# Reordering of the ScalarE and VectorE work inside one iteration of the attention and routing software pipeline

A Trainium2 kernel in raw Bass, reviewed for correctness before it was run.

## The reference

~~~python
import numpy as np
import jax
import jax.numpy as jnp
def _softmax(x, axis=-1):
    return jax.nn.softmax(x, axis=axis)
def _gelu(x):
    return jax.nn.gelu(x, approximate=True)
def _silu(x):
    return jax.nn.silu(x)
def _sigmoid(x):
    return jax.nn.sigmoid(x)
def _layernorm(x, axis=-1, eps=1e-05):
    m = jnp.mean(x, axis=axis, keepdims=True)
    v = jnp.var(x, axis=axis, keepdims=True)
    return (x - m) / jnp.sqrt(v + eps)
def _scatter_add(tgt, idx, src, axis=0):
    return tgt.at[idx].add(src)
def _segment_sum(src, seg, n):
    return jax.ops.segment_sum(src, seg, n)
kernel_name = 'mk_early_fusion_d1_tok_img768_r4_755968'
def setup_inputs(seed: int=0):
    np.random.seed(seed)
    _w = jnp.asarray
    def _rec_inputs():
        import jax
        import jax.numpy as jnp
        _rk = jax.random.key(seed)
        x = -0.000222058 + 0.999998 * jax.random.normal(jax.random.fold_in(_rk, 1), (32, 64, 64, 3), jnp.float32)
        txt = -0.00015822 + 0.554492 * jax.random.normal(jax.random.fold_in(_rk, 2), (32, 32, 192), jnp.float32)
        return (x, txt)
    x, txt = _rec_inputs()
    def _L0_tok_setup():
        import jax, jax.numpy as jnp
        import numpy as np
        PATCH = 16
        def _extract_patches(x, p):
            B, H, W, C = x.shape
            x = x.reshape(B, H // p, p, W // p, p, C)
            x = x.transpose(0, 1, 3, 2, 4, 5)
            return x.reshape(B, H // p * (W // p), p * p * C)
        key = jax.random.key(seed)
        k1, k2, k3 = jax.random.split(key, 3)
        B, H, W, C = (128, 64, 64, 3)
        patch_dim = PATCH * PATCH * C
        hidden = 192
        n_patches = H // PATCH * (W // PATCH)
        x = jax.random.normal(k1, (B, H, W, C), dtype=jnp.float32)
        Wp = jax.random.normal(k2, (patch_dim, hidden), dtype=jnp.float32) * 0.02
        b = jnp.zeros((hidden,), dtype=jnp.float32)
        pos_emb = jax.random.normal(k3, (n_patches, hidden), dtype=jnp.float32) * 0.02
        return {'x': x, 'W': Wp, 'b': b, 'pos_emb': pos_emb}
    _L0_tok_all = _L0_tok_setup()
    _L0_tok_in = {k: v for k, v in _L0_tok_all.items() if k in ('W', 'b', 'pos_emb')}
    del _L0_tok_all
    def _L0_attn_setup():
        import jax, jax.numpy as jnp
        import numpy as np
        ROPE_THETA = 10000.0
        def rope(x):
            B, S, D = x.shape
            half = D // 2
            inv_freq = 1.0 / ROPE_THETA ** (jnp.arange(half, dtype=jnp.float32) * 2.0 / D)
            ang = jnp.arange(S, dtype=jnp.float32)[:, None] * inv_freq[None, :]
            cos, sin = (jnp.cos(ang), jnp.sin(ang))
            x1, x2 = (x[..., 0::2], x[..., 1::2])
            r1 = x1 * cos - x2 * sin
            r2 = x1 * sin + x2 * cos
            return jnp.stack([r1, r2], axis=-1).reshape(B, S, D)
        key = jax.random.key(seed)
        ks = jax.random.split(key, 9)
        B, S, D = (4, 512, 192)
        w = 0.02
        return {'X': jax.random.normal(ks[0], (B, S, D), dtype=jnp.float32), 'Wq': jax.random.normal(ks[1], (D, D), dtype=jnp.float32) * w, 'bq': jnp.zeros((D,), dtype=jnp.float32), 'Wk': jax.random.normal(ks[2], (D, D), dtype=jnp.float32) * w, 'bk': jnp.zeros((D,), dtype=jnp.float32), 'Wv': jax.random.normal(ks[3], (D, D), dtype=jnp.float32) * w, 'bv': jnp.zeros((D,), dtype=jnp.float32), 'Wo': jax.random.normal(ks[4], (D, D), dtype=jnp.float32) * w, 'bo': jnp.zeros((D,), dtype=jnp.float32)}
    _L0_attn_all = _L0_attn_setup()
    _L0_attn_in = {k: v for k, v in _L0_attn_all.items() if k in ('Wq', 'bq', 'Wk', 'bk', 'Wv', 'bv', 'Wo', 'bo')}
    del _L0_attn_all
    def _L0_ffn_setup():
        import jax, jax.numpy as jnp
        import numpy as np
        import math
        B, S, D = (4, 1024, 192)
        E = 8
        TOP_K = 2
        H = 512
        CAP_F = 1.25
        EPS = 1e-06
        ALPHA = 1.0
        key = jax.random.key(seed)
        k0, k1, k2, k3 = jax.random.split(key, 4)
        x = jax.random.normal(k0, (B, S, D), jnp.float32)
        gate_w = jax.random.normal(k1, (E, D), jnp.float32) * 0.02
        w13 = jax.random.normal(k2, (E, 2 * H, D), jnp.float32) * 0.02
        w2 = jax.random.normal(k3, (E, D, H), jnp.float32) * 0.02
        norm_w = jnp.ones((E, D), jnp.float32)
        return {'x': x, 'gate_w': gate_w, 'w13': w13, 'w2': w2, 'norm_w': norm_w}
    _L0_ffn_all = _L0_ffn_setup()
    _L0_ffn_in = {k: v for k, v in _L0_ffn_all.items() if k in ('gate_w', 'w13', 'w2', 'norm_w')}
    del _L0_ffn_all
    return {'x': x, 'txt': txt, 'L0_tok_W': _L0_tok_in['W'], 'L0_tok_b': _L0_tok_in['b'], 'L0_tok_pos_emb': _L0_tok_in['pos_emb'], 'L0_attn_Wq': _L0_attn_in['Wq'], 'L0_attn_bq': _L0_attn_in['bq'], 'L0_attn_Wk': _L0_attn_in['Wk'], 'L0_attn_bk': _L0_attn_in['bk'], 'L0_attn_Wv': _L0_attn_in['Wv'], 'L0_attn_bv': _L0_attn_in['bv'], 'L0_attn_Wo': _L0_attn_in['Wo'], 'L0_attn_bo': _L0_attn_in['bo'], 'L0_ffn_gate_w': _L0_ffn_in['gate_w'], 'L0_ffn_w13': _L0_ffn_in['w13'], 'L0_ffn_w2': _L0_ffn_in['w2'], 'L0_ffn_norm_w': _L0_ffn_in['norm_w']}
def reference(x, txt, L0_tok_W, L0_tok_b, L0_tok_pos_emb, L0_attn_Wq, L0_attn_bq, L0_attn_Wk, L0_attn_bk, L0_attn_Wv, L0_attn_bv, L0_attn_Wo, L0_attn_bo, L0_ffn_gate_w, L0_ffn_w13, L0_ffn_w2, L0_ffn_norm_w):
    import jax
    import jax.numpy as jnp
    def _L0_tok_ref(x, W, b, pos_emb):
        import jax, jax.numpy as jnp
        import numpy as np
        PATCH = 16
        def _extract_patches(x, p):
            B, H, W, C = x.shape
            x = x.reshape(B, H // p, p, W // p, p, C)
            x = x.transpose(0, 1, 3, 2, 4, 5)
            return x.reshape(B, H // p * (W // p), p * p * C)
        patches = _extract_patches(x, PATCH)
        proj = jnp.einsum('bnd,dh->bnh', patches, W) + b
        return proj + pos_emb[None, :, :]
    def _L0_attn_ref(X, Wq, bq, Wk, bk, Wv, bv, Wo, bo):
        import jax, jax.numpy as jnp
        import numpy as np
        ROPE_THETA = 10000.0
        def rope(x):
            B, S, D = x.shape
            half = D // 2
            inv_freq = 1.0 / ROPE_THETA ** (jnp.arange(half, dtype=jnp.float32) * 2.0 / D)
            ang = jnp.arange(S, dtype=jnp.float32)[:, None] * inv_freq[None, :]
            cos, sin = (jnp.cos(ang), jnp.sin(ang))
            x1, x2 = (x[..., 0::2], x[..., 1::2])
            r1 = x1 * cos - x2 * sin
            r2 = x1 * sin + x2 * cos
            return jnp.stack([r1, r2], axis=-1).reshape(B, S, D)
        NUM_HEADS = 12
        B, S, D = X.shape
        hd = D // NUM_HEADS
        q = rope(X @ Wq + bq)
        k = rope(X @ Wk + bk)
        v = X @ Wv + bv
        qh = q.reshape(B, S, NUM_HEADS, hd)
        kh = k.reshape(B, S, NUM_HEADS, hd)
        vh = v.reshape(B, S, NUM_HEADS, hd)
        scores = jnp.einsum('bqhd,bkhd->bhqk', qh, kh) / jnp.sqrt(jnp.float32(hd))
        causal = jnp.tril(jnp.ones((S, S), dtype=bool))
        scores = jnp.where(causal[None, None, :, :], scores, -jnp.inf)
        weights = jax.nn.softmax(scores, axis=-1)
        out = jnp.einsum('bhqk,bkhd->bqhd', weights, vh).reshape(B, S, D)
        return out @ Wo + bo
    def _L0_ffn_ref(x, gate_w, w13, w2, norm_w):
        import jax, jax.numpy as jnp
        import numpy as np
        import math
        B, S, D = (4, 1024, 192)
        E = 8
        TOP_K = 2
        H = 512
        CAP_F = 1.25
        EPS = 1e-06
        ALPHA = 1.0
        Bx, Sx, Dx = x.shape
        N = Bx * Sx
        cap = int(math.ceil(CAP_F * TOP_K * N / E))
        xf = x.reshape(N, Dx)
        logits = xf.astype(jnp.float32) @ gate_w.T
        probs = jax.nn.softmax(logits, axis=-1)
        top_p, top_i = jax.lax.top_k(probs, TOP_K)
        w = top_p / jnp.sum(top_p, axis=-1, keepdims=True)
        flat_e = top_i.reshape(-1)
        onehot = jax.nn.one_hot(flat_e, E, dtype=jnp.int32)
        pos = jnp.take_along_axis(jnp.cumsum(onehot, axis=0) - 1, flat_e[:, None], axis=1)[:, 0]
        keep = pos < cap
        didx = flat_e * cap + jnp.minimum(pos, cap - 1)
        safe = jnp.where(keep, didx, E * cap)
        x_rep = jnp.repeat(xf, TOP_K, axis=0)
        buf = jnp.zeros((E * cap + 1, Dx), x.dtype).at[safe].set(x_rep)
        buf = buf[:-1].reshape(E, cap, Dx)
        z = 2.0 * buf
        z = z * jax.lax.rsqrt(jnp.mean(z * z, axis=-1, keepdims=True) + EPS)
        z = z * norm_w[:, None, :]
        gu = jnp.einsum('ecd,ehd->ech', z, w13)
        g, u = jnp.split(gu, 2, axis=-1)
        y = buf + ALPHA * jnp.einsum('ech,edh->ecd', jax.nn.silu(g) * u, w2)
        y_tok = y.reshape(E * cap, Dx)[didx]
        cw = (w.reshape(-1) * keep.astype(w.dtype)).astype(x.dtype)
        out = (cw[:, None] * y_tok).reshape(N, TOP_K, Dx).sum(axis=1)
        return out.reshape(Bx, Sx, Dx)
    h = _L0_tok_ref(x, L0_tok_W, L0_tok_b, L0_tok_pos_emb)
    h = jnp.concatenate([h, txt], axis=1)
    h = h + _L0_attn_ref(_layernorm(h, axis=-1), L0_attn_Wq, L0_attn_bq, L0_attn_Wk, L0_attn_bk, L0_attn_Wv, L0_attn_bv, L0_attn_Wo, L0_attn_bo)
    h = h + _L0_ffn_ref(_layernorm(h, axis=-1), L0_ffn_gate_w, L0_ffn_w13, L0_ffn_w2, L0_ffn_norm_w)
    return h
_drawn_inputs = setup_inputs
def setup_inputs(seed=0):
    import zlib
    import numpy as np
    out = dict(_drawn_inputs(seed))
    spreads = {'L0_tok_b': (0.0, 0.1),
     'L0_attn_bq': (0.0, 0.8),
     'L0_attn_bk': (0.0, 0.8),
     'L0_attn_bv': (0.0, 0.1),
     'L0_attn_bo': (0.0, 0.1),
     'L0_ffn_norm_w': (1.0, 0.6)}
    factors = {'L0_attn_Wq': 8.0, 'L0_attn_Wk': 8.0, 'L0_ffn_w13': 6.339, 'L0_ffn_w2': 6.264}
    for name, (base, spread) in spreads.items():
        noise = np.random.default_rng([zlib.crc32(name.encode()), seed]).standard_normal(out[name].shape)
        drawn = base * np.exp(spread * noise) if base else spread * noise
        out[name] = jnp.asarray(drawn.astype(out[name].dtype))
    for name, factor in factors.items():
        out[name] = (out[name] * factor).astype(out[name].dtype)
    return out
~~~

## The kernel before

This version passed the check below.

Parts that the change does not touch are left out, as marked.

~~~python
from contextlib import ExitStack
import numpy as np
import concourse.bass as bass
from concourse import mybir
F32 = mybir.dt.float32
BF16 = mybir.dt.bfloat16
U32 = mybir.dt.uint32
ALU = mybir.AluOpType
ACT = mybir.ActivationFunctionType
AX = mybir.AxisListType
P = 128
B, IMG, PATCH, CH = 32, 64, 16, 3
NPATCH = (IMG // PATCH) ** 2
PDIM = PATCH * PATCH * CH
PK = PDIM // P
NTXT = 32
S = NPATCH + NTXT
D = 192
D0, D1 = P, D - P
HEADS, HD = 12, 16
HG = HEADS // 4
NT = B // 2
HALF = 64
N = B * S
E, H = 8, 512
MH = H // P
CAP = -(-5 * 2 * N // (4 * E))
CC, CR = 4, CAP // 4
ROW = D + E + 2
W_COL, ID_COL, RMS_COL = D, D + E, D + E + 1
SPP = E * CAP // P
FAR = 1.0e5
LN_EPS, RMS_EPS = 1e-5, 1e-6
assert CAP == 480 and N == 1536
def shape_constants():
# ... lines 36 to 51 left out
    c["mask"] = np.tile(mask, (1, HEADS))
    live = np.zeros(P, bool)
    live[:S] = live[HALF:HALF + S] = True
    experts = np.tile(np.arange(E, dtype=np.float32), (P, 1))
# ... lines 56 to 73 left out
SMALL = SPARE0 + SPP
PEEL = 6
STEPS = {"B": 1, "C": 1, "R1": 3, "R2": 8}
def build(nc, patches, txt, posb, tokb, tokw, wqkv, wo, gate, w13, w2, normw,
          rope, mask, small, order, ident, out):
    slots = nc.dram_tensor("slots", (E * CAP, ROW), F32, kind="Internal").ap()
    fused = nc.dram_tensor("patch_tokens", (B * NPATCH, D), F32, kind="Internal").ap()
    with ExitStack() as ctx:
        def sb(name, shape, dt=F32):
            return ctx.enter_context(nc.sbuf_tensor(name, shape, dt))
        def sem(name):
            return ctx.enter_context(nc.semaphore(name))
# ... lines 86 to 167 left out
        bank = [ctx.enter_context(nc.psum_tensor(f"bank{i}", [P, 512], F32)) for i in range(8)]
# ... lines 169 to 191 left out
        s_hots = sem("hots_ready"); s_pos = sem("positions"); s_slot = sem("slot_ready")
        s_disp = sem("slots_written"); sR1 = sem("vector_step_R1")
        sR2 = sem("vector_step_R2"); s_rowx = sem("row_x_ready")
        s_w = [sem("expert_weights_even"), sem("expert_weights_odd")]; s_nw = sem("norm_w_in")
        s_zs = [sem("slots_in_even"), sem("slots_in_odd")]
# ... lines 197 to 213 left out
        def _(sp):
# ... lines 215 to 222 left out
            for two in range(2):
                at = two * HALF + NPATCH
                sp.dma_start(h_all[at:at + NTXT, :, :], tx[two]).then_inc(s_txt, 16)
            sp.dma_start(rope_sb[:, :, :], rope.rearrange("p (a b) -> p a b", a=2)).then_inc(s_const, 16)
            sp.dma_start(mask_sb[:, :, :], mask.rearrange("p (a b) -> p a b", a=HEADS)).then_inc(s_const, 16)
            sp.dma_start(small_sb[:, :], small).then_inc(s_const, 16)
            sp.dma_start(orderf_sb[:, :], order).then_inc(s_const, 16)
            sp.dma_start(wqkv0_sb[:, :], wqkv[0:P, :]).then_inc(s_wqkv, 16)
# ... lines 231 to 239 left out
            for two in range(2):
                sp.dma_start(h_all[two * HALF:two * HALF + NPATCH, :, :], fu[two]).then_inc(s_ptok_in, 16)
            sp.wait_ge(s_zero, 1)
            sp.dma_start(out[N:N + CAP, :].rearrange("(c p) d -> p c d", p=CR),
                         zero_sb[0:CR, 0:CC, 0:D]).then_inc(s_h_out, 16)
            sp.dma_start(nw0_sb[:, :], normw[0:P, :]).then_inc(s_nw, 16)
            sp.dma_start(nw1_sb[:, :], normw[P:D, :]).then_inc(s_nw, 16)
            def load_weights(e, par):
                sp.dma_start(w13a_sb[:, par, :], w13[bass.ds(e * D, P), :]).then_inc(s_w[par], 16)
                sp.dma_start(w13b_sb[:, par, :], w13[bass.ds(e * D + P, D1), :]).then_inc(s_w[par], 16)
                sp.dma_start(w2_sb[:, par, :, :],
                             w2[bass.ds(e * H, H), :].rearrange("(m p) d -> p m d", p=P)).then_inc(s_w[par], 16)
            def load_slots(e, par):
                sp.dma_start(zs[:, par, :, :],
                             slots[bass.ds(e * CAP, CAP), :].rearrange("(c p) r -> p c r", p=CR)).then_inc(s_zs[par], 16)
            load_weights(0, 0)
            load_weights(1, 1)
            sp.wait_ge(s_x2, NT)
            ho = out[0:N, :].rearrange("(b s) d -> b s d", s=S).rearrange("(t two) s d -> two s t d", two=2)
            for two in range(2):
                sp.dma_start(ho[two], h_all[two * HALF:two * HALF + S, :, :]).then_inc(s_h_out, 16)
            sp.wait_ge(s_disp, 32 * NT + 16)
            load_slots(0, 0)
            load_slots(1, 1)
# ... lines 264 to 272 left out
        def _(pe):
# ... lines 274 to 282 left out
            pe.wait_ge(s_wo, 64)
            pe.wait_ge(s_ones, 1)
            pe.wait_ge(s_ptok, 4)
            def iteration(i, half, i0, quad, a, b, c, d, m, r1, r2):
                par = quad % 2
                if a:
                    pe.wait_ge(s_xn, i + 1)
# ... lines 290 to 320 left out
                if a:
                    pe.wait_ge(s_xT, i + 1)
                    x0 = xT0[:, :, :, :].rearrange("p a b c -> p (a b c)")
                    x1 = xT1[:, :, :, :].rearrange("p a b c -> p (a b c)")
                    pe.matmul(bank[4][:, 0:2 * D], x0[:, HALF:3 * HALF], wqkv0_sb[:, 0:2 * D], start=True, stop=False)
                    pe.matmul(bank[4][:, 0:2 * D], x1[:, HALF:3 * HALF], wqkv1_sb[:, 0:2 * D], start=False, stop=True)
                    if i0 >= 1:
                        pe.wait_ge(s_v, 4 * i)
                    for two in range(2):
                        o = bank[5][:, two * D:(two + 1) * D]
                        pe.matmul(o, x0[:, two * P:(two + 1) * P], wqkv0_sb[:, 2 * D:3 * D], start=True, stop=False)
                        mm = pe.matmul(o, x1[:, two * P:(two + 1) * P], wqkv1_sb[:, 2 * D:3 * D], start=False, stop=True)
                    mm.then_inc(s_qkv, 1)
                if d:
                    pe.wait_ge(s_x2, i - 2)
                    if i0 >= 4:
                        pe.wait_ge(s_lg, i - 3)
                    if i0 >= 6 and not par:
                        pe.wait_ge(sR2, STEPS["R2"] * (half - 3) + 2)
                    pe.transpose(bank[7][:, 0:P], x2[:, 1 - par, 0:D0], ident_sb[:, :])
                    pe.transpose(bank[7][0:D1, P:2 * P], x2[:, 1 - par, D0:D], ident_sb[:, :]).then_inc(s_x2t, 1)
                if b:
                    pe.wait_ge(s_exp, i)
# ... lines 344 to 359 left out
                if d:
                    pe.wait_ge(s_x2T, i - 2)
                elif r1:
                    pe.wait_ge(s_lg, i - 3)
                if r1:
                    pe.wait_ge(s_hots, half - 1)
                    p0 = 2 * P
                    pe.matmul(bank[7][:, p0:p0 + E], order_sb[:, 0:P], hots[:, 0, :], start=True, stop=True)
                    pe.matmul(bank[7][:, p0 + E:p0 + 2 * E], order_sb[:, 0:P], hots[:, 1, :], start=True, stop=False)
                    pe.matmul(bank[7][:, p0 + E:p0 + 2 * E], order_sb[:, P:2 * P], hots[:, 0, :], start=False, stop=True)
                    pe.matmul(bank[7][:, p0 + 2 * E:p0 + 3 * E], order_sb[:, P:2 * P], hots[:, 0, :], start=True, stop=False)
                    pe.matmul(bank[7][:, p0 + 2 * E:p0 + 3 * E], order_sb[:, P:2 * P], hots[:, 1, :],
                              start=False, stop=True).then_inc(s_pos, 1)
                if d:
                    pe.matmul(bank[7][:, 0:E], x2T0[:, :], gate_sb[:, 0, :], start=True, stop=False)
                    pe.matmul(bank[7][:, 0:E], x2T1[:, :], gate_sb[0:D1, 1, :], start=False, stop=True).then_inc(s_gate, 1)
                if c:
                    pe.wait_ge(s_oT, i - 1)
                    pe.matmul(bank[6][:, 0:D], oT0[:, :], wo0_sb[:, :], start=True, stop=False)
                    pe.matmul(bank[6][:, 0:D], oT1[:, :], wo1_sb[:, :], start=False, stop=True).then_inc(s_proj, 1)
            pipeline(pe, iteration)
            def turn(e, par):
# ... lines 382 to 386 left out
            def expert(e, e0, par, more):
                pe.wait_ge(s_w[par], 24 * (e - par) + 48)
                pe.wait_ge(s_z, 2 * (e + 1))
                for m in range(MH):
# ... lines 391 to 393 left out
                    for r in range(2):
                        cols = slice(r * H + m * P, r * H + (m + 1) * P)
                        pe.matmul(bank[q + r][:, 0:CAP], w13a_sb[:, par, cols], z0[:, par, :], start=True, stop=False)
                        mm = pe.matmul(bank[q + r][:, 0:CAP], w13b_sb[:, par, cols], z1[:, par, :], start=False, stop=True)
                    mm.then_inc(s_up, 1)
                if more:
# ... lines 400 to 407 left out
                                       start=(m == 0), stop=(m == MH - 1))
                    if c % 2 == 1:
                        mm.then_inc(s_down, 1)
            turn(0, 0)
            expert(0, 0, 0, True)
            expert(1, 1, 1, True)
            with pe.Fori(1, E // 2 - 1) as pair:
                expert(pair * 2, 2, 0, True)
                expert(pair * 2 + 1, 3, 1, True)
            expert(E - 2, E - 2, 0, True)
            expert(E - 1, E - 1, 1, False)
        @block.scalar
        def _(act):
            act.wait_ge(s_ones, 1)
            def iteration(i, half, i0, quad, a, b, c, d, m, r1, r2):
                par = quad % 2
                if a:
                    act.wait_ge(s_xt, i + 1)
                    if i0 >= 1:
                        act.wait_ge(s_qkv, i)
                    for n, xT, at in ((P, xT0, 0), (D1, xT1, P)):
                        turned = bank[4][0:n, at:at + P].rearrange("p (a c) -> p a c", a=2)
                        ins = act.copy(xT[0:n, :, :, :], turned.unsqueeze(2).to_broadcast([n, 2, 2, HALF]))
                    ins.then_inc(s_xT, 1)
                if d:
                    act.wait_ge(s_x2, i - 2)
                    if i0 >= 5:
                        act.wait_ge(s_ms, i - 4)
                    act.activation(squares[:, :], x2[:, 1 - par, :], ACT.Square, scale=D ** -0.5,
                                   accum_out=ssq[:, 1 - par:2 - par]).then_inc(s_ssq, 1)
                    if i0 >= 6:
                        act.wait_ge(s_disp, 32 * (i - 6) + 16)
                    act.copy(rows[:, (quad + 1) % 4, 0:D],
                             x2[:, 1 - par, :]).then_inc(s_rowx, 1)
                if r1:
                    act.wait_ge(s_diff, half - 1)
                    if i0 >= 6:
                        act.wait_ge(sR2, STEPS["R2"] * (half - 2))
                    act.activation(ratio[:, :], gapd[:, :], ACT.Exp).then_inc(s_ratio, 1)
                if b:
                    act.wait_ge(s_sh, i)
                    if i0 >= 2:
                        act.wait_ge(s_pt, 2 * (i - 1))
                    act.activation(pr[:, :, 0:S], sm[:, :].rearrange("p (h k) -> p h k", k=S), ACT.Exp).then_inc(s_exp, 1)
                if a:
                    act.wait_ge(s_qkv, i + 1)
                    if i0 >= 2:
                        act.wait_ge(s_pv, i - 1)
                    for two in range(2):
                        for odd in range(2):
                            lo = odd * HALF
                            act.copy(vbd[lo:lo + HALF, par, two, :, odd, 0:HD],
                                     bank[5][lo:lo + HALF, two * D:(two + 1) * D].rearrange(
                                         "p (a b d) -> p a b d", b=2, d=HD)[:, :, odd, :]).then_inc(s_v, 1)
                if b:
                    for r in range(2):
                        act.wait_ge(s_pt, 2 * (i - 1) + r + 1)
                        if r == 0 and i0 >= 3:
                            act.wait_ge(s_pv, i - 2)
                        act.copy(pT[:, 1 - par, 3 * r:3 * r + 3, :].rearrange("p a b -> p (a b)"),
                                 bank[r][:, 0:3 * P]).then_inc(s_pT, 1)
                if d:
                    act.wait_ge(s_x2t, i - 2)
                    if i0 >= 4:
                        act.wait_ge(s_gate, i - 3)
                    act.copy(x2T0[:, :], bank[7][:, 0:P])
                    act.copy(x2T1[:, :], bank[7][0:D1, P:2 * P]).then_inc(s_x2T, 1)
                if c:
                    act.wait_ge(s_ot, i - 1)
                    if i0 >= 3:
                        act.wait_ge(s_proj, i - 2)
                    act.copy(oT0[:, :], bank[6][:, 0:P])
                    act.copy(oT1[0:D1, :], bank[6][0:D1, P:2 * P]).then_inc(s_oT, 1)
                if a:
                    act.wait_ge(s_qkt, 2 * i + 1)
                    if i0 >= 2:
                        act.wait_ge(s_sc, i - 1)
                    act.copy(qT[:, par, :, :].rearrange("p a b -> p (a b)"), bank[2][:, 0:3 * P]).then_inc(s_qkT, 1)
                    act.wait_ge(s_qkt, 2 * i + 2)
                    for j in range(4):
                        rows_k = bank[3][32 * j:32 * j + 32, 0:3 * P].rearrange("p (g two k) -> p two g k", g=HG, two=2)
                        act.copy(kbd[32 * j:32 * j + 32, par, :, :, j, :], rows_k[:, :, :, 0:S]).then_inc(s_qkT, 1)
            pipeline(act, iteration)
            def prepare(e, e0, par):
                act.wait_ge(s_zt, e + 1)
                if e0 >= 2:
                    act.wait_ge(s_up, MH * (e - 1))
                idx = e
                act.mul(z0[:, par, :], bank[4][:, 0:CAP], nw0_sb[:, bass.ds(idx, 1)]).then_inc(s_z, 1)
                act.mul(z1[:, par, :], bank[5][0:D1, 0:CAP], nw1_sb[:, bass.ds(idx, 1)]).then_inc(s_z, 1)
            def expert(e, e0, par, more):
                for m in range(MH):
                    act.wait_ge(s_up, MH * e + m + 1)
                    if e0 >= 1 or m >= 2:
                        act.wait_ge(s_hT, MH * e + m - 1)
                    act.activation(sg[:, m % 2, :], bank[2 * (m % 2)][:, 0:CAP], ACT.Silu).then_inc(s_silu, 1)
                if more:
                    prepare(e + 1, e0 + 1, 1 - par)
                for c in range(CC):
                    act.wait_ge(s_yx, 2 * e + c // 2 + 1)
                    if e0 >= 1 and c == 0:
                        act.wait_ge(s_add, 64 * e)
                    act.mul(yw[:, c, :], yx[:, c, :], zs[:, par, c, bass.ds(e + W_COL, 1)]).then_inc(s_yw, 1)
            act.wait_ge(s_nw, 32)
            prepare(0, 0, 0)
# ... lines 513 to 517 left out
            expert(E - 2, E - 2, 0, True)
            expert(E - 1, E - 1, 1, False)
        @block.vector
        def _(dve):
# ... lines 522 to 527 left out
            dve.memset(pr[:, :, :], 0.0)
            dve.memset(count[:, :], 0.0)
            dve.memset(vbd[:, :, :, :, :, :], 0.0).then_inc(s_pre, 1)
            dve.wait_ge(s_pre, 2)
            dve.memset(vbd[0:HALF, :, :, :, 0, HD:HD + 1], 1.0)
            dve.memset(vbd[HALF:P, :, :, :, 1, HD:HD + 1], 1.0).then_inc(s_ones, 1)
            dve.wait_ge(s_posb, 32)
            dve.tensor_tensor(posb_sb[:, :], posb_sb[:, :], tokb_sb[:, :], ALU.add).then_inc(s_posum, 1)
            dve.wait_ge(s_posum, 1)
            for g in range(4):
                dve.wait_ge(s_pe_tok, g + 1)
                dve.tensor_tensor(ptok_sb[:, g, :], bank[g][:, 0:D], posb_sb[:, :], ALU.add).then_inc(s_ptok, 1)
            dve.wait_ge(s_const, 16 * 5)
            dve.tensor_copy(zero_sb[:, :, ID_COL], small_sb[:, SPARE0:SPARE0 + SPP]).then_inc(s_zero, 1)
            dve.tensor_copy(order_sb[:, :], orderf_sb[:, :]).then_inc(s_order, 1)
            dve.wait_ge(s_gaps, 1)
            dve.wait_ge(s_txt, 32)
            dve.wait_ge(s_ptok_in, 32)
            for t in range(NT):
                ins = dve.bn_stats(stats[:, t, :], h_all[:, t, :])
            ins.then_inc(s_pre, 1)
            dve.wait_ge(s_pre, 3)
            for t in range(NT):
                ins = dve.bn_aggr(mv[:, t, :], stats[:, t, :])
            ins.then_inc(s_pre, 1)
            dve.wait_ge(s_pre, 4)
            dve.tensor_scalar(ve1[:, :], mv[:, :, 1], LN_EPS, None, ALU.add).then_inc(s_stat, 1)
            dve.wait_ge(s_rstd1, 1)
            def norm1(t, t0):
                if t0 >= 1:
                    dve.wait_ge(s_xt, t)
                dve.tensor_scalar(xn[:, :], h_all[:, bass.ds(t, 1), :].rearrange("p a d -> p (a d)"),
                                  mv[:, bass.ds(t, 1), 0], rstd1[:, bass.ds(t, 1)],
                                  ALU.subtract, ALU.mult).then_inc(s_xn, 1)
            def steps(sem_, name, t):
                k = [0]
                def link(ins, wait=True):
                    k[0] += 1
                    ins.then_inc(sem_, 1)
                    if wait:
                        dve.wait_ge(sem_, STEPS[name] * t + k[0])
                def done():
                    assert k[0] == STEPS[name], (name, k[0])
                return link, done
            norm1(0, 0)
            def iteration(i, half, i0, quad, a, b, c, d, m, r1, r2):
                par = quad % 2
                if d:
                    dve.wait_ge(s_rstd2, i - 2)
                    if i0 >= 5:
                        dve.wait_ge(s_rowx, i - 4)
                        dve.wait_ge(s_x2t, i - 4)
                    dve.tensor_scalar(x2[:, 1 - par, :], h_all[:, bass.ds(i - 3, 1), :].rearrange("p a d -> p (a d)"),
                                      mv2[:, 0:1], rstd2[:, :], ALU.subtract, ALU.mult).then_inc(s_x2, 1)
                if m:
                    q = par
                    dve.wait_ge(s_gate, i - 3)
                    dve.tensor_copy(lg[:, :], bank[7][:, 0:E]).then_inc(s_lg, 1)
                    dve.wait_ge(s_ones, 1)
                    dve.wait_ge(s_lg, i - 3)
                    dve.max(top[:, q, :], lg[:, :]).then_inc(s_top, 1)
                    dve.wait_ge(s_ones, 1)
                    dve.wait_ge(s_top, i - 3)
                    dve.max_index(choice[:, q, :], top[:, q, :], lg[:, :]).then_inc(s_choice, 1)
                    dve.wait_ge(s_choice, i - 3)
                    dve.tensor_copy(chosen[:, 2 * q:2 * q + 2], choice[:, q, 0:2]).then_inc(s_chosen, 1)
                    if r1:
                        dve.wait_ge(s_chosen, i - 3)
                if r1:
                    link, done = steps(sR1, "R1", half - 2)
                    dve.tensor_tensor(gapd[:, :], top[:, :, 1], top[:, :, 0], ALU.subtract).then_inc(s_diff, 1)
                    ex = small_sb[:, EXP0:EXP0 + E].unsqueeze(1).to_broadcast([P, 4, E])
                    link(dve.tensor_tensor(hot[:, :, :, :].rearrange("p a b e -> p (a b) e"), ex,
                                           chosen[:, :].unsqueeze(2).to_broadcast([P, 4, E]), ALU.is_equal))
                    dve.tensor_tensor(hots[:, :, :], hot[:, :, 0, :], hot[:, :, 1, :], ALU.add).then_inc(s_hots, 1)
                    link(dve.tensor_scalar(base[:, :], chosen[:, :], float(CAP), small_sb[:, GAP0:GAP0 + 1],
                                           ALU.mult, ALU.add), wait=False)
                    link(dve.tensor_copy(over[:, :], chosen[:, :]), wait=False)
                    done()
                if r2:
                    link, done = steps(sR2, "R2", half - 3)
                    dve.wait_ge(s_pos, half - 2)
                    p0 = 2 * P
                    link(dve.tensor_tensor(pos[:, :, :], bank[7][:, p0:p0 + 2 * E].rearrange("p (a e) -> p a e", a=2),
                                           count[:, :].unsqueeze(1).to_broadcast([P, 2, E]), ALU.add))
                    link(dve.tensor_tensor(count[:, :], bank[7][:, p0 + 2 * E:p0 + 3 * E], count[:, :], ALU.add), wait=False)
                    dve.tensor_tensor(posk[:, :, :, :], hot[:, :, :, :],
                                      pos[:, :, :].unsqueeze(2).to_broadcast([P, 2, 2, E]), ALU.mult)
                    dve.wait_ge(s_ratio, half - 2)
                    link(dve.tensor_scalar(total[:, :], ratio[:, :], 1.0, None, ALU.add))
                    link(dve.tensor_reduce(pk[:, :], posk[:, :, :, :].rearrange("p a b e -> p (a b) e"), AX.X, ALU.add),
                         wait=False)
                    link(dve.reciprocal(wts[:, :, 0], total[:, :]))
                    link(dve.tensor_tensor(base[:, :], base[:, :], pk[:, :], ALU.add), wait=False)
                    dve.tensor_tensor(wts[:, :, 1], wts[:, :, 0], ratio[:, :], ALU.mult)
                    link(dve.tensor_scalar(over[:, :], pk[:, :], float(CAP), FAR, ALU.is_ge, ALU.mult))
                    if i0 >= 6:
                        dve.wait_ge(s_disp, 64 * (half - 3) + 16)
                    dve.tensor_tensor(slot[:, :],
                                      over[:, :], base[:, :], ALU.add)
                    link(dve.tensor_tensor(wk[:, :, :, :], hot[:, :, :, :],
                                           wts[:, :, :].unsqueeze(3).to_broadcast([P, 2, 2, E]), ALU.mult))
                    dve.tensor_tensor(rows[:, (quad + 2) % 4:(quad + 2) % 4 + 2, W_COL:W_COL + E], wk[:, :, 0, :], wk[:, :, 1, :],
                                      ALU.add).then_inc(s_slot, 1)
                    done()
                if b:
                    link, done = steps(sB, "B", i - 1)
                    dve.wait_ge(s_sc, i)
                    if i0 >= 2:
                        dve.wait_ge(s_exp, i - 1)
                    dve.tensor_tensor(sm[:, 0:8 * S], bank[0][:, 0:8 * S],
                                      mask_sb[:, 0:8, :].rearrange("p a b -> p (a b)"), ALU.add)
                    dve.tensor_tensor(sm[:, 8 * S:12 * S], bank[1][:, 0:4 * S],
                                      mask_sb[:, 8:12, :].rearrange("p a b -> p (a b)"), ALU.add).then_inc(s_scread, 1)
                    dve.wait_ge(s_scread, i)
                    sm3 = sm[:, :].rearrange("p (h k) -> p h k", k=S)
                    link(dve.tensor_reduce(mx[:, :], sm3, AX.X, ALU.max))
                    dve.tensor_tensor(sm3, sm3, mx[:, :].unsqueeze(2).to_broadcast([P, HEADS, S]),
                                      ALU.subtract).then_inc(s_sh, 1)
                    done()
                if a:
                    dve.wait_ge(s_qkv, i + 1)
                    if i0 >= 1:
                        dve.wait_ge(s_qk, i)
                    q2 = bank[4][:, 0:2 * D]
                    dve.tensor_tensor(rc[:, :], q2, rope_sb[:, 0, :], ALU.mult)
                    pairs = q2.rearrange("p (n two) -> p n two", two=2)
                    rs2 = rs[:, :].rearrange("p (n two) -> p n two", two=2)
                    sn2 = rope_sb[:, 1, :].rearrange("p (n two) -> p n two", two=2)
                    dve.tensor_tensor(rs2[:, :, 0], pairs[:, :, 1], sn2[:, :, 0], ALU.mult)
                    dve.tensor_tensor(rs2[:, :, 1], pairs[:, :, 0], sn2[:, :, 1], ALU.mult).then_inc(s_rope, 1)
                if c:
                    link, done = steps(sC, "C", i - 2)
                    dve.wait_ge(s_pv, i - 1)
                    o4 = bank[6][:, 0:HEADS * (HD + 1)].rearrange("p (h d) -> p h d", h=HEADS)
                    link(dve.reciprocal(rden[:, :], o4[:, :, HD]))
                    if i0 >= 3:
                        dve.wait_ge(s_ot, i - 2)
                    dve.tensor_tensor(att[:, :].rearrange("p (h d) -> p h d", h=HEADS), o4[:, :, 0:HD],
                                      rden[:, :].unsqueeze(2).to_broadcast([P, HEADS, HD]),
                                      ALU.mult).then_inc(s_att, 1)
                if a and i0 + 1 < NT:
                    norm1(i + 1, i0 + 1)
                if c:
                    dve.wait_ge(s_proj, i - 1)
                    ht = h_all[:, bass.ds(i - 2, 1), :].rearrange("p a d -> p (a d)")
                    dve.tensor_tensor(ht, bank[6][:, 0:D], ht, ALU.add).then_inc(s_res, 1)
                    dve.wait_ge(s_ones, 1)
                    dve.wait_ge(s_res, i - 1)
                    dve.bn_stats(st2[:, :], ht).then_inc(s_st2, 1)
                    dve.wait_ge(s_ones, 1)
                    dve.wait_ge(s_st2, i - 1)
                    dve.bn_aggr(mv2[:, :], st2[:, :]).then_inc(s_mv2, 1)
                    dve.wait_ge(s_mv2, i - 1)
                    if i0 >= 3:
                        dve.wait_ge(s_rstd2, i - 2)
                    dve.tensor_scalar(ve2[:, :], mv2[:, 1:2], LN_EPS, None, ALU.add).then_inc(s_var2, 1)
                    done()
            pipeline(dve, iteration)
            def scale(e, e0, par):
                dve.wait_ge(s_zs[par], 8 * (e - par) + 16)
                if e0 >= 1:
                    dve.wait_ge(s_zt, e)
                if e0 >= 2:
                    dve.wait_ge(s_add, 64 * (e - 1))
                dve.tensor_copy(tok[:, par, :], zs[:, par, :, ID_COL]).then_inc(s_tok, 1)
                for c in range(CC):
                    dve.tensor_scalar(zn[:, c, :], zs[:, par, c, 0:D], zs[:, par, c, RMS_COL:RMS_COL + 1],
                                      None, ALU.mult).then_inc(s_zn, 1)
            def expert(e, e0, par, more):
                if more:
                    scale(e + 1, e0 + 1, 1 - par)
                for m in range(MH):
                    dve.wait_ge(s_silu, MH * e + m + 1)
                    if e0 >= 1 and m == 0:
                        dve.wait_ge(s_down, 2 * e)
                    dve.tensor_tensor(hT[:, m, :], sg[:, m % 2, :], bank[2 * (m % 2) + 1][:, 0:CAP],
                                      ALU.mult).then_inc(s_hT, 1)
                for r in range(2):
                    dve.wait_ge(s_down, 2 * e + r + 1)
                    if e0 >= 1 and r == 0:
                        dve.wait_ge(s_yw, CC * e)
                    dve.tensor_tensor(yx[:, 2 * r:2 * r + 2, :],
                                      bank[6 + r][0:CR, 0:2 * D].rearrange("p (a d) -> p a d", a=2),
                                      zs[:, par, 2 * r:2 * r + 2, 0:D], ALU.add).then_inc(s_yx, 1)
            scale(0, 0, 0)
            expert(0, 0, 0, True)
            expert(1, 1, 1, True)
# ... lines 716 to 718 left out
            expert(E - 2, E - 2, 0, True)
            expert(E - 1, E - 1, 1, False)
        @block.gpsimd
        def _(pool):
            pool.memset(h_all[32:64, :, :], 0.0)
            pool.memset(h_all[96:P, :, :], 0.0).then_inc(s_gaps, 1)
            pool.wait_ge(s_zero, 1)
            pool.dma_start(slots.rearrange("(p r) c -> p r c", p=P), zero_sb[:, :, :]).then_inc(s_disp, 16)
            pool.wait_ge(s_const, 16 * 5)
            pool.wait_ge(s_stat, 1)
            pool.tensor_tensor(rstd1[:, :], ve1[:, :], small_sb[:, POW0:POW0 + NT], ALU.pow).then_inc(s_rstd1, 1)
            def iteration(i, half, i0, quad, a, b, c, d, m, r1, r2):
                par = quad % 2
                if d:
                    q = 1 - par
                    pool.wait_ge(s_ssq, i - 2)
                    pool.tensor_tensor(ms[:, q:q + 1], ssq[:, q:q + 1], small_sb[:, EPS0:EPS0 + 1],
                                       ALU.add).then_inc(s_ms, 1)
                    pool.wait_ge(s_ms, i - 2)
                    if i0 >= 6:
                        pool.wait_ge(s_disp, 32 * (i - 6) + 16)
                        pool.wait_ge(s_ms, i - 2)
                    r = (quad + 1) % 4
                    pool.tensor_copy(rows[:, r, ID_COL:ID_COL + 1], small_sb[:, bass.ds(i + (IDS0 - 3), 1)])
                    pool.tensor_tensor(rows[:, r, RMS_COL:RMS_COL + 1], ms[:, q:q + 1],
                                       small_sb[:, POW0:POW0 + 1], ALU.pow).then_inc(s_rms, 1)
                if a:
                    pool.wait_ge(s_rope, i + 1)
                    if i0 >= 1:
                        pool.wait_ge(s_qkt, 2 * i)
                    if i0 == PEEL:
                        pool.wait_ge(s_hots, half - 2)
                        pool.wait_ge(s_rowx, i - 5)
                    pool.tensor_tensor(qk[:, :, :, 0:HD].rearrange("p a h d -> p (a h) d"),
                                       rc[:, :].rearrange("p (h d) -> p h d", d=HD),
                                       rs[:, :].rearrange("p (h d) -> p h d", d=HD), ALU.add).then_inc(s_qk, 1)
                if i0 == PEEL:
                    pool.wait_ge(s_disp, 16)
                for t, q in ([(i - 6, par)] if i0 >= 6 else []) + ([(i - 5, 1)] if i0 == NT + 4 else []):
                    pool.wait_ge(s_ones, 1)
                    pool.wait_ge(s_slot, half - 2)
                    pool.wait_ge(s_rms, t + 1)
                    pool.wait_ge(s_rowx, t + 1)
                    for k in range(2):
                        pool.indirect_dma_start(
                            out=slots, out_offset=bass.IndirectOffsetOnAxis(
                                ap=slot[:, 2 * q + k:2 * q + k + 1], axis=0),
                            in_=rows[:, (quad + 2 + (q - par)) % 4, :], in_offset=None,
                            bounds_check=E * CAP - 1, oob_is_err=False).then_inc(s_disp, 16)
                if c:
                    pool.wait_ge(s_var2, i - 1)
                    if i0 >= 3:
                        pool.wait_ge(s_x2, i - 2)
                    pool.tensor_tensor(rstd2[:, :], ve2[:, :], small_sb[:, POW0:POW0 + 1],
                                       ALU.pow).then_inc(s_rstd2, 1)
            pipeline(pool, iteration)
            pool.wait_ge(s_h_out, 48)
            for e in range(E):
# ... lines 777 to 779 left out
                for c in range(CC):
                    pool.wait_ge(s_yw, CC * e + c + 1)
                    pool.indirect_dma_start(
                        out=out, out_offset=bass.IndirectOffsetOnAxis(ap=tok[:, e % 2, c:c + 1], axis=0),
                        in_=yw[:, c, :], in_offset=None,
                        bounds_check=N + CAP - 1, oob_is_err=True, compute_op=ALU.add).then_inc(s_add, 16)
            pool.wait_ge(s_add, 64 * E)
_INS = ["patches", "txt", "posb", "tokb", "tokw", "wqkv", "wo", "gate", "w13", "w2", "normw",
        "rope", "mask", "small", "order", "ident"]
def kernel(x, txt, L0_tok_W, L0_tok_b, L0_tok_pos_emb, L0_attn_Wq, L0_attn_bq, L0_attn_Wk, L0_attn_bk,
# ... lines 790 to 793 left out
    g = IMG // PATCH
    a = {k: np.asarray(v) for k, v in locals().copy().items() if isinstance(v, np.ndarray) or hasattr(v, "dtype")}
    flat = a["x"].reshape(B, g, PATCH, g, PATCH, CH).transpose(2, 4, 5, 0, 1, 3).reshape(PK, P, B * NPATCH)
    arrays = {
        "patches": flat.transpose(1, 0, 2),
        "txt": a["txt"],
        "posb": np.tile(a["L0_tok_pos_emb"], (P // NPATCH, 1)),
        "tokb": np.tile(a["L0_tok_b"][None, :], (P, 1)),
        "tokw": a["L0_tok_W"].reshape(PK, P, D).transpose(1, 0, 2),
        "wqkv": np.concatenate([
            np.concatenate([a["L0_attn_Wq"], a["L0_attn_Wk"], a["L0_attn_Wv"]], axis=1),
            np.concatenate([a["L0_attn_bq"], a["L0_attn_bk"], a["L0_attn_bv"]])[None, :]], axis=0),
        "wo": np.concatenate([a["L0_attn_Wo"], a["L0_attn_bo"][None, :]], axis=0),
        "gate": a["L0_ffn_gate_w"].T,
        "w13": a["L0_ffn_w13"].transpose(0, 2, 1).reshape(E * D, 2 * H),
# ... lines 809 to 811 left out
    }
    nc = bacc.Bacc("TRN2", target_bir_lowering=False, num_devices=1)
    feeds, args = {}, []
    for name in _INS:
        arr = np.ascontiguousarray(arrays[name])
        feeds[f"in_{name}"] = arr
        args.append(nc.dram_tensor(f"in_{name}", arr.shape, mybir.dt.from_np(arr.dtype), kind="ExternalInput").ap())
    args.append(nc.dram_tensor("out_rows", (N + CAP, D), F32, kind="ExternalOutput").ap())
# ... lines 820 to 823 left out
~~~

## The change

The change shortens the critical path of each pipeline iteration by putting the attention softmax first on ScalarE and VectorE and pushing second-layernorm and routing work later. Only the reads that free PSUM bank 7 stay at the top of the VectorE iteration: the logits copy, and the position and count adds. The rest of top-2 selection, the one-hot step and the slot computation run after the attention normalisation and `norm1`. On ScalarE the square, row copy and gap exponential move behind the softmax and V copies.

~~~diff
--- before.py
+++ after.py
@@ -428,23 +428,8 @@
                     for n, xT, at in ((P, xT0, 0), (D1, xT1, P)):
                         turned = bank[4][0:n, at:at + P].rearrange("p (a c) -> p a c", a=2)
                         ins = act.copy(xT[0:n, :, :, :], turned.unsqueeze(2).to_broadcast([n, 2, 2, HALF]))
                     ins.then_inc(s_xT, 1)
-                if d:
-                    act.wait_ge(s_x2, i - 2)
-                    if i0 >= 5:
-                        act.wait_ge(s_ms, i - 4)
-                    act.activation(squares[:, :], x2[:, 1 - par, :], ACT.Square, scale=D ** -0.5,
-                                   accum_out=ssq[:, 1 - par:2 - par]).then_inc(s_ssq, 1)
-                    if i0 >= 6:
-                        act.wait_ge(s_disp, 32 * (i - 6) + 16)
-                    act.copy(rows[:, (quad + 1) % 4, 0:D],
-                             x2[:, 1 - par, :]).then_inc(s_rowx, 1)
-                if r1:
-                    act.wait_ge(s_diff, half - 1)
-                    if i0 >= 6:
-                        act.wait_ge(sR2, STEPS["R2"] * (half - 2))
-                    act.activation(ratio[:, :], gapd[:, :], ACT.Exp).then_inc(s_ratio, 1)
                 if b:
                     act.wait_ge(s_sh, i)
                     if i0 >= 2:
                         act.wait_ge(s_pt, 2 * (i - 1))
@@ -458,8 +443,18 @@
                             lo = odd * HALF
                             act.copy(vbd[lo:lo + HALF, par, two, :, odd, 0:HD],
                                      bank[5][lo:lo + HALF, two * D:(two + 1) * D].rearrange(
                                          "p (a b d) -> p a b d", b=2, d=HD)[:, :, odd, :]).then_inc(s_v, 1)
+                if d:
+                    act.wait_ge(s_x2, i - 2)
+                    if i0 >= 5:
+                        act.wait_ge(s_ms, i - 4)
+                    act.activation(squares[:, :], x2[:, 1 - par, :], ACT.Square, scale=D ** -0.5,
+                                   accum_out=ssq[:, 1 - par:2 - par]).then_inc(s_ssq, 1)
+                    if i0 >= 6:
+                        act.wait_ge(s_disp, 32 * (i - 6) + 16)
+                    act.copy(rows[:, (quad + 1) % 4, 0:D],
+                             x2[:, 1 - par, :]).then_inc(s_rowx, 1)
                 if b:
                     for r in range(2):
                         act.wait_ge(s_pt, 2 * (i - 1) + r + 1)
                         if r == 0 and i0 >= 3:
@@ -477,8 +472,13 @@
                     if i0 >= 3:
                         act.wait_ge(s_proj, i - 2)
                     act.copy(oT0[:, :], bank[6][:, 0:P])
                     act.copy(oT1[0:D1, :], bank[6][0:D1, P:2 * P]).then_inc(s_oT, 1)
+                if r1:
+                    act.wait_ge(s_diff, half - 1)
+                    if i0 >= 6:
+                        act.wait_ge(sR2, STEPS["R2"] * (half - 2))
+                    act.activation(ratio[:, :], gapd[:, :], ACT.Exp).then_inc(s_ratio, 1)
                 if a:
                     act.wait_ge(s_qkt, 2 * i + 1)
                     if i0 >= 2:
                         act.wait_ge(s_sc, i - 1)
@@ -571,66 +571,19 @@
                 return link, done
             norm1(0, 0)
             def iteration(i, half, i0, quad, a, b, c, d, m, r1, r2):
                 par = quad % 2
-                if d:
-                    dve.wait_ge(s_rstd2, i - 2)
-                    if i0 >= 5:
-                        dve.wait_ge(s_rowx, i - 4)
-                        dve.wait_ge(s_x2t, i - 4)
-                    dve.tensor_scalar(x2[:, 1 - par, :], h_all[:, bass.ds(i - 3, 1), :].rearrange("p a d -> p (a d)"),
-                                      mv2[:, 0:1], rstd2[:, :], ALU.subtract, ALU.mult).then_inc(s_x2, 1)
                 if m:
-                    q = par
                     dve.wait_ge(s_gate, i - 3)
                     dve.tensor_copy(lg[:, :], bank[7][:, 0:E]).then_inc(s_lg, 1)
-                    dve.wait_ge(s_ones, 1)
-                    dve.wait_ge(s_lg, i - 3)
-                    dve.max(top[:, q, :], lg[:, :]).then_inc(s_top, 1)
-                    dve.wait_ge(s_ones, 1)
-                    dve.wait_ge(s_top, i - 3)
-                    dve.max_index(choice[:, q, :], top[:, q, :], lg[:, :]).then_inc(s_choice, 1)
-                    dve.wait_ge(s_choice, i - 3)
-                    dve.tensor_copy(chosen[:, 2 * q:2 * q + 2], choice[:, q, 0:2]).then_inc(s_chosen, 1)
-                    if r1:
-                        dve.wait_ge(s_chosen, i - 3)
-                if r1:
-                    link, done = steps(sR1, "R1", half - 2)
-                    dve.tensor_tensor(gapd[:, :], top[:, :, 1], top[:, :, 0], ALU.subtract).then_inc(s_diff, 1)
-                    ex = small_sb[:, EXP0:EXP0 + E].unsqueeze(1).to_broadcast([P, 4, E])
-                    link(dve.tensor_tensor(hot[:, :, :, :].rearrange("p a b e -> p (a b) e"), ex,
-                                           chosen[:, :].unsqueeze(2).to_broadcast([P, 4, E]), ALU.is_equal))
-                    dve.tensor_tensor(hots[:, :, :], hot[:, :, 0, :], hot[:, :, 1, :], ALU.add).then_inc(s_hots, 1)
-                    link(dve.tensor_scalar(base[:, :], chosen[:, :], float(CAP), small_sb[:, GAP0:GAP0 + 1],
-                                           ALU.mult, ALU.add), wait=False)
-                    link(dve.tensor_copy(over[:, :], chosen[:, :]), wait=False)
-                    done()
                 if r2:
-                    link, done = steps(sR2, "R2", half - 3)
+                    link_r2, done_r2 = steps(sR2, "R2", half - 3)
                     dve.wait_ge(s_pos, half - 2)
                     p0 = 2 * P
-                    link(dve.tensor_tensor(pos[:, :, :], bank[7][:, p0:p0 + 2 * E].rearrange("p (a e) -> p a e", a=2),
-                                           count[:, :].unsqueeze(1).to_broadcast([P, 2, E]), ALU.add))
-                    link(dve.tensor_tensor(count[:, :], bank[7][:, p0 + 2 * E:p0 + 3 * E], count[:, :], ALU.add), wait=False)
-                    dve.tensor_tensor(posk[:, :, :, :], hot[:, :, :, :],
-                                      pos[:, :, :].unsqueeze(2).to_broadcast([P, 2, 2, E]), ALU.mult)
-                    dve.wait_ge(s_ratio, half - 2)
-                    link(dve.tensor_scalar(total[:, :], ratio[:, :], 1.0, None, ALU.add))
-                    link(dve.tensor_reduce(pk[:, :], posk[:, :, :, :].rearrange("p a b e -> p (a b) e"), AX.X, ALU.add),
-                         wait=False)
-                    link(dve.reciprocal(wts[:, :, 0], total[:, :]))
-                    link(dve.tensor_tensor(base[:, :], base[:, :], pk[:, :], ALU.add), wait=False)
-                    dve.tensor_tensor(wts[:, :, 1], wts[:, :, 0], ratio[:, :], ALU.mult)
-                    link(dve.tensor_scalar(over[:, :], pk[:, :], float(CAP), FAR, ALU.is_ge, ALU.mult))
-                    if i0 >= 6:
-                        dve.wait_ge(s_disp, 64 * (half - 3) + 16)
-                    dve.tensor_tensor(slot[:, :],
-                                      over[:, :], base[:, :], ALU.add)
-                    link(dve.tensor_tensor(wk[:, :, :, :], hot[:, :, :, :],
-                                           wts[:, :, :].unsqueeze(3).to_broadcast([P, 2, 2, E]), ALU.mult))
-                    dve.tensor_tensor(rows[:, (quad + 2) % 4:(quad + 2) % 4 + 2, W_COL:W_COL + E], wk[:, :, 0, :], wk[:, :, 1, :],
-                                      ALU.add).then_inc(s_slot, 1)
-                    done()
+                    link_r2(dve.tensor_tensor(pos[:, :, :], bank[7][:, p0:p0 + 2 * E].rearrange("p (a e) -> p a e", a=2),
+                                              count[:, :].unsqueeze(1).to_broadcast([P, 2, E]), ALU.add))
+                    link_r2(dve.tensor_tensor(count[:, :], bank[7][:, p0 + 2 * E:p0 + 3 * E], count[:, :], ALU.add),
+                            wait=False)
                 if b:
                     link, done = steps(sB, "B", i - 1)
                     dve.wait_ge(s_sc, i)
                     if i0 >= 2:
@@ -644,8 +597,15 @@
                     link(dve.tensor_reduce(mx[:, :], sm3, AX.X, ALU.max))
                     dve.tensor_tensor(sm3, sm3, mx[:, :].unsqueeze(2).to_broadcast([P, HEADS, S]),
                                       ALU.subtract).then_inc(s_sh, 1)
                     done()
+                if d:
+                    dve.wait_ge(s_rstd2, i - 2)
+                    if i0 >= 5:
+                        dve.wait_ge(s_rowx, i - 4)
+                        dve.wait_ge(s_x2t, i - 4)
+                    dve.tensor_scalar(x2[:, 1 - par, :], h_all[:, bass.ds(i - 3, 1), :].rearrange("p a d -> p (a d)"),
+                                      mv2[:, 0:1], rstd2[:, :], ALU.subtract, ALU.mult).then_inc(s_x2, 1)
                 if a:
                     dve.wait_ge(s_qkv, i + 1)
                     if i0 >= 1:
                         dve.wait_ge(s_qk, i)
@@ -667,8 +627,53 @@
                                       rden[:, :].unsqueeze(2).to_broadcast([P, HEADS, HD]),
                                       ALU.mult).then_inc(s_att, 1)
                 if a and i0 + 1 < NT:
                     norm1(i + 1, i0 + 1)
+                if m:
+                    q = par
+                    dve.wait_ge(s_ones, 1)
+                    dve.wait_ge(s_lg, i - 3)
+                    dve.max(top[:, q, :], lg[:, :]).then_inc(s_top, 1)
+                    dve.wait_ge(s_ones, 1)
+                    dve.wait_ge(s_top, i - 3)
+                    dve.max_index(choice[:, q, :], top[:, q, :], lg[:, :]).then_inc(s_choice, 1)
+                    dve.wait_ge(s_choice, i - 3)
+                    dve.tensor_copy(chosen[:, 2 * q:2 * q + 2], choice[:, q, 0:2]).then_inc(s_chosen, 1)
+                    if r1:
+                        dve.wait_ge(s_chosen, i - 3)
+                if r1:
+                    link, done = steps(sR1, "R1", half - 2)
+                    dve.tensor_tensor(gapd[:, :], top[:, :, 1], top[:, :, 0], ALU.subtract).then_inc(s_diff, 1)
+                    ex = small_sb[:, EXP0:EXP0 + E].unsqueeze(1).to_broadcast([P, 4, E])
+                    link(dve.tensor_tensor(hot[:, :, :, :].rearrange("p a b e -> p (a b) e"), ex,
+                                           chosen[:, :].unsqueeze(2).to_broadcast([P, 4, E]), ALU.is_equal))
+                    dve.tensor_tensor(hots[:, :, :], hot[:, :, 0, :], hot[:, :, 1, :], ALU.add).then_inc(s_hots, 1)
+                    link(dve.tensor_scalar(base[:, :], chosen[:, :], float(CAP), small_sb[:, GAP0:GAP0 + 1],
+                                           ALU.mult, ALU.add), wait=False)
+                    link(dve.tensor_copy(over[:, :], chosen[:, :]), wait=False)
+                    done()
+                if r2:
+                    link, done = link_r2, done_r2
+                    dve.wait_ge(sR2, STEPS["R2"] * (half - 3) + 2)
+                    dve.tensor_tensor(posk[:, :, :, :], hot[:, :, :, :],
+                                      pos[:, :, :].unsqueeze(2).to_broadcast([P, 2, 2, E]), ALU.mult)
+                    dve.wait_ge(s_ratio, half - 2)
+                    link(dve.tensor_scalar(total[:, :], ratio[:, :], 1.0, None, ALU.add))
+                    link(dve.tensor_reduce(pk[:, :], posk[:, :, :, :].rearrange("p a b e -> p (a b) e"), AX.X, ALU.add),
+                         wait=False)
+                    link(dve.reciprocal(wts[:, :, 0], total[:, :]))
+                    link(dve.tensor_tensor(base[:, :], base[:, :], pk[:, :], ALU.add), wait=False)
+                    dve.tensor_tensor(wts[:, :, 1], wts[:, :, 0], ratio[:, :], ALU.mult)
+                    link(dve.tensor_scalar(over[:, :], pk[:, :], float(CAP), FAR, ALU.is_ge, ALU.mult))
+                    if i0 >= 6:
+                        dve.wait_ge(s_disp, 64 * (half - 3) + 16)
+                    dve.tensor_tensor(slot[:, :],
+                                      over[:, :], base[:, :], ALU.add)
+                    link(dve.tensor_tensor(wk[:, :, :, :], hot[:, :, :, :],
+                                           wts[:, :, :].unsqueeze(3).to_broadcast([P, 2, 2, E]), ALU.mult))
+                    dve.tensor_tensor(rows[:, (quad + 2) % 4:(quad + 2) % 4 + 2, W_COL:W_COL + E], wk[:, :, 0, :], wk[:, :, 1, :],
+                                      ALU.add).then_inc(s_slot, 1)
+                    done()
                 if c:
                     dve.wait_ge(s_proj, i - 1)
                     ht = h_all[:, bass.ds(i - 2, 1), :].rearrange("p a d -> p (a d)")
                     dve.tensor_tensor(ht, bank[6][:, 0:D], ht, ALU.add).then_inc(s_res, 1)
~~~

## The check

The check is the build for the chip, then a run in the instruction-level simulator with its race detector on. The run must end, and the outputs must be finite and agree with the reference within bounds. The ways it can end:

A. it passes
B. a data race: two accesses to the same memory (SBUF, PSUM or DRAM) that nothing orders, a PSUM bank conflict among them
C. a semaphore race: a wait that different increments can meet, or an increment or clear that is not ordered with a wait and can change what the wait sees
D. deadlock or hang: instructions wait on each other for ever, whether the build finds the cycle, the simulator stops, or the run times out
E. NaN or inf turns up in an output or on the way
F. wrong values: finite, but they differ from the reference by more than the check allows
G. a read of memory that was never written or still holds another tile's data, or an access out of bounds
H. the build refuses the kernel: no space, an operand or instruction that the hardware rules do not allow, or a check of the builder such as low-precision accumulation
I. the chip stops the program with an error

## The review, before the run

The order on PE, Pool and SP is unchanged, so the risks are a wait cycle, an ordering that used to be implied, and the split R2 step counter. The bodies of `pipeline` and part of the PE code are not shown. The visible counts fix the stages: a is tile i, b is i-1, c is i-2, d is i-3, m is i-4, r1 is odd i from 5 to 19, r2 is even i from 6 to 20.

**Bank 7.** The Trainium skill's page "PSUM — Partial Sum Buffer" says two engines on one bank and quadrant collide even for reads.
- PE's transposes wait for `s_lg, i - 3` and, on even trips, `STEPS["R2"] * (half - 3) + 2`. Both increments still come at the top of the VectorE iteration: the `lg` copy, then `pos` and `count`.
- ScalarE's `x2T` copies follow `s_x2t`, so they follow those reads.
- The VectorE reads follow `s_gate, i - 3` and `s_pos, half - 2`, both from PE's previous trip.
- At i=19 there is no d, and `elif r1` supplies the `s_lg` wait.

**R2 counter.** `link_r2` keeps one `k` across both halves: pos 1, count 2, total 3, pk 4, reciprocal 5, base 6, over 7, wk 8. That matches `STEPS["R2"]`. The b block rebinds `link`, and the late half restores it with `link, done = link_r2, done_r2`.

**Trailing `done()` in c.** It now calls the r1 or r2 closure on those trips. Those hold 3 and 8, so the assert passes. No `link` call remains in that tail.

**Cycles.**
- VectorE b needs `s_sc, i`, which PE issues before its wait on `s_x2`. VectorE d then needs `s_rstd2, i - 2`, from Pool's previous trip.
- PE's `s_hots, half - 1` now waits for a later VectorE point. Everything before it needs only earlier PE work: `s_qkv, i + 1`, `s_pv, i - 1`, `s_xt, i + 1`. r1 precedes VectorE's `s_proj, i - 1`, which is the wait that would have closed a loop.
- ScalarE's squares follow the `vbd` copies, which need `s_qkv` and `s_pv`. Pool's `s_ssq` then releases `s_qk`, which PE needs only after the qkv matmuls.
- ScalarE's ratio waits for `s_diff` after `oT`. VectorE reaches r1 without needing anything ScalarE issues after that point. r2 takes `s_ratio, half - 2` from the previous trip.
- Pool's dispatch waits for `s_slot`. r2 needs only tile i-7's DMAs, which Pool issued one trip earlier.

**Buffers.**
- `x2`: rewriting is guarded by `s_rowx, i - 4` and `s_x2t, i - 4`, both kept.
- `mv2`, `rstd2`: d still precedes the c tail that rewrites `mv2`, and Pool waits for `s_x2, i - 2`.
- `gapd`: its next write is after r2's `s_ratio`. `ratio`: guarded by `sR2, 8 * (half - 2)`.
- `hots`: PE's read is closed by `s_pos` before the next r1. `hot`, `base`: r2 still precedes the next r1.
- `rows`, `slot`: the `s_disp` waits moved with their writers. Tile i-7 gives `32 * (i - 6) + 16`, equal to `64 * (half - 3) + 16` on even trips.
- `s_disp` ambiguity: Pool waits for tile i-7 before issuing tile i-6 through i=18, and the last r2 waits for all of tiles 0 to 13.

**Same-engine reads.** "VectorE: DVE Perf Modes" warns that back-to-back VectorE reads are not safe without a wait. `max` still waits for `s_lg`, `max_index` for `s_top`, the `chosen` copy for `s_choice`, r1 for `s_chosen`. `posk` gains an explicit wait for step 2. The no-wait `base` write is covered by later waited instructions, even at i=19 to 20, where the order is as before.

**Head and tail.** i=4 runs m without r1 or r2. i=17 has c, d, m and r1. i=18 has d, m and r2. i=19 has m and r1. i=20 has r2. `s_x2` still reaches 16 for SP. Shapes, dtypes and arithmetic are untouched.

The least trusted place is PE's `s_hots` wait against VectorE's late r1, since it spans code not shown. An unseen PE wait would have to depend on routing results early in a trip to break it, and the visible waits leave no need for one.

A 88%, B 4%, C 1%, D 4%, E 0.5%, F 1%, G 0.5%, H 1%, I 0%.

Forecast: A

## The result

The version passed the check.

## Which parts matter

Each of these was run through the same check:

- the change without its part at lines 432 to 446 (from `if d:`) of the kernel before: failed with a data race ("RaceCondition: Single-core race (core 0) / WRITE(squares) without proper synchronization with prior op WRITE(squares) which is Activation instruction #44, but this WRITE is only synchronized with Activation instructions through #43. / Prior Instruction I-1472 : ACT Activation wait:S[x2_ready]>=1 out=[dt.float32@squares_set:[[192, 128], [1, 192]], dt.float32@ssq_set:[[2, 128], [1, 1]]] in=[dt.float32@x2_set:[[384, 128], [1, 192]], 0, 0.07216878364870322, 0] func=ActivationFunctionType.Square  update:S[square_sum]++1")
- the change without its part at lines 671 to 671 (from `if c:`) of the kernel before: deadlocked ("DeadlockException: Deadlock detected! / simulate(): machine quiescent with 33 timeline(s) still parked — deadlock: /   core 0 I-1571: parked on SemWait { wait: SyncWait { sync_type: semaphore, id: 159, ant_name: Some("logit_gap"), wait_mode: sem_ge_imm, wait_value: Some(1), wait_reg: None }, receive_overhead_ns: 8 }")

## Why

The pass shows that every visible wait is still met after the move and that the detector finds no unordered pair. The places that carried the risk follow.

**`squares`.** It is one buffer, written by the Square of every d trip. `act.wait_ge(s_ms, i - 4)` reaches only two trips back, so it does not order neighbouring writes. From trip 4 on, these steps do:
- Trip i-1's Square raises `s_ssq`.
- Pool's d block waits on that before its c block raises `s_rstd2`.
- VectorE's `dve.wait_ge(s_rstd2, i - 2)` precedes `x2`.
- ScalarE's `act.wait_ge(s_x2, i - 2)` precedes the next Square.

This chain does not depend on where d stands inside the ScalarE trip. The run without the part at lines 432 to 446 keeps the old d and r1 blocks as well as the new ones, so a trip issues Square twice. The detector reported two writes of `squares`, the prior one waiting for `x2_ready` of 1. That value is i - 2 at i = 3, the first d trip. No wait on ScalarE between the two copies follows from the first Square.

**Bank 7.** PE's transposes wait for `s_lg, i - 3` (from trip 4) and, on even trips from 6, for the second R2 step. The logits copy and the `pos` and `count` adds stay at the top of the VectorE trip. ScalarE's copies follow `s_x2t`.

**Routing after `norm1`.** In PE's order, `pe.wait_ge(s_hots, half - 1)` stands before the projection that raises `s_proj`. In VectorE's order, the r1 block that raises `s_hots` stands before `dve.wait_ge(s_proj, i - 1)`. So VectorE raises `s_hots` without needing that projection. With r1 behind the tail, VectorE would wait for the projection and PE for `s_hots`, on odd trips 5 to 17 (not run).

**d before the tail.** The `x2` step reads `mv2` before the c tail rewrites it. Behind the tail it would also close a loop: PE waits for `s_x2` before the projection, and VectorE would wait for `s_proj` before raising `s_x2` (not run).

**The inserted late half.** It holds the only visible increment of `s_diff`. In the run without the part at line 671 it is absent. A timeline parked on `logit_gap` at 1, which fits ScalarE's `s_diff, half - 1` at i = 5, where half is 2. Nothing remained to meet it.

**R2 count.** `link_r2` counts 1 and 2 early, and `link, done = link_r2, done_r2` resumes at 3 and ends at 8. Without that rebinding the late links on trip 6 would count in the c block's closure for `sC`, and `done()` would fail its assert while the kernel is built (not run).

**Not settled.** Both runs break the pairing of deletion and insertion. They show that the ScalarE blocks must not be doubled and that the VectorE half must not be left out, not that this order is the only valid one. No run shows a speed gain. The race message does not print the later instruction's trip; the duplicate reading is inferred from the diff.

## On a chip

The pass does not show that the new order is faster on a chip. The page "SBUF — State Buffer" of the Trainium skill says a VectorE instruction with two SBUF inputs and a GpSimd instruction that reads SBUF exclude each other, so moving VectorE work may move stalls. Nothing shown reports a chip run.

## The review in hindsight

The forecast was right. The deciding step was to place r1 against the projection: "r1 precedes VectorE's `s_proj, i - 1`, which is the wait that would have closed a loop." It compared code order on both engines and did not stop at whether a wait exists. The count of the split R2 steps, 1 to 8 through one closure, was also worked out and holds.

One real gap is that `squares` is missing from the buffer list. It is a single scratch buffer written by the moved Square, and its nearest wait, `s_ms, i - 4`, reaches only two trips back. The chain through `s_ssq`, `s_rstd2` and `s_x2` closes it, but the review never traced it, and one of the runs with a part left out failed on that very buffer.

The remark that `posk` "gains an explicit wait for step 2" is true. That wait is not what makes `pos` safe, though: the early `link_r2` on `pos` already waits for step 1.

## What to carry to other kernels

When blocks are moved inside a pipelined trip, check that each is deleted and inserted exactly once. A block left in both places raced on its single scratch buffer here, and a producer left out parked its waiter for ever.
List every buffer a moved block writes, scratch outputs included, and name the semaphore chain that orders one trip's write with the next.
For each moved increment, list the waits that now stand before it on the same engine, and compare its waiter's place with the increments those waits need.
